# A change to a kernel

A Trainium2 kernel in raw Bass. Each change is traced through the code before it is run; then its result is given, and at the end why.

## The inputs

From the reference program:

~~~python
kernel_name = 'mk_seq_preln_d1_jaxref_r8_34bab7'
~~~

The reference program's inputs, by name, type and shape:

~~~text
L0_attn_x: float32 [2, 2048, 128]
L0_attn_in_W: float32 [128, 128]
L0_attn_in_b: float32 [128]
L0_attn_log_dt: float32 [128]
L0_attn_C: float32 [128, 32, 2]
L0_attn_log_A_real: float32 [128, 32]
L0_attn_A_imag: float32 [128, 32]
L0_attn_D_skip: float32 [128]
L0_attn_glu_W: float32 [256, 128]
L0_attn_glu_b: float32 [256]
L0_attn_out_W: float32 [128, 128]
L0_attn_out_b: float32 [128]
L0_ffn_router_w: float32 [128, 14]
L0_ffn_rms_w: float32 [14, 128]
L0_ffn_w1: float32 [14, 128, 256]
L0_ffn_w2: float32 [14, 256, 128]
L0_ffn_rms_w_s: float32 [2, 128]
L0_ffn_w1_s: float32 [2, 128, 256]
L0_ffn_w2_s: float32 [2, 256, 128]
~~~

## The kernel

This version passes the check below. Parts that the changes do not touch are left out, as marked.

~~~python
from contextlib import ExitStack
import numpy as np
import concourse.bass as bass
from concourse import mybir
F32 = mybir.dt.float32
U32 = mybir.dt.uint32
ALU = mybir.AluOpType
ACT = mybir.ActivationFunctionType
AX = mybir.AxisListType
P = 128
LN_EPS = 1e-5
RMS_EPS = 1.1920929e-07
# ... lines 13 to 19 left out
def build_kernel(nc, x, in_w, in_b, log_dt, c_par, log_a, a_imag, d_skip, glu_w, glu_b,
                 out_w, out_b, router_w, rms_w, w1, w2, rms_ws, w1s, w2s, out):
    B, L, D = x.shape
    N = a_imag.shape[1]
    NT = B * L // P
    NC = L // P
    NPAIR = D // 2
    NG, HG = 4, D // 4
    PG = HG // 2
    NX = D // 4
    E, ES, HID = w1.shape[0], w1s.shape[0], w1.shape[2]
    EA, HC = E + ES, HID // P
    TOKENS = B * L
    ROUTES = 2 * TOKENS
    STEP = 6
    NBLK = -(-(ROUTES // P + E - 1) // STEP) * STEP
    UNROLL = 2 * STEP
    LOOPS = (NBLK - STEP) // UNROLL
    LOADS = NBLK - STEP + UNROLL
    RB = TOKENS // P + 1
    NULL = E * RB
    NROW = (NULL + 1) * P
# ... lines 42 to 52 stand in the diff
        def sb(name, shape, dt=F32):
            return ctx.enter_context(nc.sbuf_tensor(name, shape, dt))
        def sem(name):
            return ctx.enter_context(nc.semaphore(name))
        bank = [ctx.enter_context(nc.psum_tensor(f"bank{i}", [P, 512], F32)) for i in range(8)]
        x_sb = sb("x_sb", [P, NT, D])
        xn = sb("xn", [P, NT, D])
# ... lines 60 to 63 left out
        area = sb("area", [P, 13312])
        v2_flat = v2[:].rearrange("p q s -> p (q s)")
# ... lines 66 to 79 left out
        y_sb = xn
        w1_sb = v1_flat[:, 4096:8192].rearrange("p (e m) -> p e m", e=EA)
        w2_sb = v1_flat[:, 0:4096].rearrange("p (e c d) -> p e c d", e=EA, c=HC)
        h0T = v2_flat[:, 0:4096]
# ... lines 84 to 97 stand in the diff
        exch = sb("exch", [P, P])
        srow = sb("srow", [P, 1])
        halfpi = sb("halfpi", [P, 1])
        mhalf = sb("mhalf", [P, NT])
        inb_bc = sb("inb_bc", [P, D])
        outb_bc = sb("outb_bc", [P, D])
        glub = sb("glub", [P, 2])
        dskip = sb("dskip", [HG, NG])
        wnat = v2[:, NPAIR - 4:NPAIR, :]
        wT = sb("wT", [P, 4, P])
# ... lines 108 to 131 left out
        stats = sb("stats", [P, NT, 6])
        mv = sb("mv", [P, NT, 2])
        ve = sb("ve", [P, NT])
        vars2 = sb("vars2", [P, CH, 2, 4])
# ... lines 136 to 149 stand in the diff
        rw = sb("rw", [P, E])
# ... lines 151 to 159 stand in the diff
        ptab = sb("ptab", [P, E], U32)
        xs_dram = nc.dram_tensor("xs_dram", [NROW, ROW], F32, kind="Internal")
        y_dram = nc.dram_tensor("y_dram", [ROUTES, D], F32, kind="Internal")
        ab_dram = nc.dram_tensor("ab_dram", [D, 2 * N], F32, kind="Internal")
        kp_dram = nc.dram_tensor("kp_dram", [D, 256], F32, kind="Internal")
# ... lines 165 to 170 left out
        dve_step = sem("dve_step")
# ... lines 172 to 174 left out
        abb_in = [sem(f"abb_in{g}") for g in range(NG)]
        abb_used = sem("abb_used")
        turns_ready = sem("turns_ready")
        psin_ready = sem("psin_ready")
        inv_ready = sem("inv_ready")
# ... lines 180 to 186 stand in the diff
        xn_act = sem("xn_act")
        wT_ps = sem("wT_ps")
        wT_ready = sem("wT_ready")
# ... lines 190 to 210 left out
        t0_ps = sem("t0_ps")
# ... lines 212 to 227 left out
        ew2_in = sem("ew2_in")
# ... lines 229 to 232 left out
        yT_ready = sem("yT_ready")
        ag_ps = sem("ag_ps")
        sg_ready = sem("sg_ready")
# ... lines 236 to 250 stand in the diff
        rank_ps = sem("rank_ps")
        pos_ready = sem("pos_ready")
        sh_ps = sem("sh_ps")
        sh_ready = sem("sh_ready")
        so_ps = sem("so_ps")
        so_added = sem("so_added")
        rows_out = sem("rows_out")
        xs_in = [sem(f"xs_in{z}") for z in range(UNROLL)]
# ... lines 259 to 359 left out
        def _(pool):
            g_ = nc.gpsimd
            steps = [0]
            def link(ins):
                steps[0] += 1
                ins.then_inc(pool_step, 1)
                pool.wait_ge(pool_step, steps[0])
# ... lines 367 to 439 left out
            g_.engine_nop().then_inc(q_ready, 1)
# ... lines 441 to 443 left out
            power(2)
            power(3)
# ... lines 446 to 461 stand in the diff
                link(g_.tensor_tensor(x_sb[:, rows], x_sb[:, rows], xn[:, rows], ALU.add))
                g_.tensor_tensor(x_sb[:, rows], x_sb[:, rows], outb_bc[:].unsqueeze(1).broadcast_to([P, 8, D]),
                                 ALU.add).then_inc(r0_ready, 1)
            pool.wait_ge(v1_dve, NG)
            pool.wait_ge(v1_pool, NG)
            g_.memset(area[:, 8192:12288], 0.0).then_inc(sbd_zero, 1)
            pool.wait_ge(scan_half, 1)
            for b in range(B):
                weigh_states(g_, link, b, 0, HALF).then_inc(mul_pool, 1)
# ... lines 471 to 503 stand in the diff
                                        in_=yb[:, z, :], in_offset=None, bounds_check=last_row,
                                        oob_is_err=False).then_inc(yb_out[z], 16)
# ... lines 506 to 508 left out
            with pool.Fori(0, LOOPS) as it:
                for z in range(UNROLL):
                    pool.wait_ge(yb_ready, it * UNROLL + (STEP + z + 1 + 2))
                    g_.sem_inc(pool_turn, 1)
                    send_block(z % STEP)
        @block.vector
        def _(dve):
            v = nc.vector
            steps = [0]
            def link(ins):
                steps[0] += 1
                ins.then_inc(dve_step, 1)
                dve.wait_ge(dve_step, steps[0])
# ... lines 522 to 666 left out
            for b in range(B):
                link(weigh_states(v, link, b, HALF, NC - 1))
                v.engine_nop().then_inc(mul_ready, 1)
            dve.wait_ge(sbd_zero, 1)
            for b in range(B):
                for k in (1, 3):
                    for r in range(2):
                        dst, src = state_copy(k, r, b, HALF, NC - 1)
                        last = v.tensor_copy(dst, src)
            last.then_inc(sbd_dve, 1)
            for i in range(1, 8, 2):
# ... lines 678 to 783 stand in the diff
            link(v.tensor_scalar(nb[0:1], nb[0:1], MAGIC, None, ALU.add))
            link(v.tensor_scalar(nb[0:1], nb[0:1], -MAGIC, None, ALU.add))
            link(v.tensor_tensor_scan(cnb[0:1], ones[0:1, 0:E], nb[0:1], 0.0, ALU.mult, ALU.add))
# ... lines 787 to 793 stand in the diff
            link(v.tensor_scalar(etab[0:1, :], esum[:, 0:NBLK + STEP], float(HID), None, ALU.mult))
# ... lines 795 to 801 stand in the diff
                r = dve.value_load(etab[0:1, bass.ds(at, 1)], min_val=0, max_val=(E - 1) * HID)
                v.tensor_copy(wc[:, z % STEP], v1_flat.rearrange("p (w m) -> p w m", w=2)[:, :, bass.ds(r, HID)]).then_inc(wc_ready, 1)
            dve.wait_ge(w1_ready, CH)
# ... lines 805 to 812 stand in the diff
                dve.wait_ge(yb_ps, n + 4)
                v.tensor_copy(ybi[:, z:z + 1].bitcast(U32), xs[:, row, D:D + 1].bitcast(U32))
# ... lines 815 to 819 left out
            with dve.Fori(0, LOOPS) as it:
# ... lines 821 to 826 stand in the diff
                link(v.tensor_tensor(x_sb[:, rows], x_sb[:, rows], yl[:, rows, 0:D], ALU.add))
                v.tensor_tensor(x_sb[:, rows], x_sb[:, rows], yl[:, rows, D:2 * D], ALU.add).then_inc(sum_ready, 1)
        @block.scalar
        def _(act):
            a = nc.scalar
            steps = [0]
            def link(ins):
                steps[0] += 1
                ins.then_inc(act_step, 1)
                act.wait_ge(act_step, steps[0])
# ... lines 837 to 844 left out
            act.dma_start(rw[:], router_w).then_inc(rms_in, 16)
            act.dma_start(dskip[:], d_skip.rearrange("(g p) -> p g", p=HG), allow_slow_non_contiguous=True).then_inc(b_in, 16)
            def evict_xnT(i):
# ... lines 848 to 850 left out
                a.copy(xnT[:, i % 2, :], bank[i % 2][:]).then_inc(xnT_ready, 1)
            act.wait_ge(const_ready, 1)
# ... lines 853 to 859 stand in the diff
                a.activation(mag[:, g].rearrange("p (h n) -> p h n", h=HG), abb[g][:, :, 0:N], ACT.Exp,
                             scale=srow[:, 0:1]).then_inc(mag_ready, 1)
            def sines(g):
                act.wait_ge(arg_ready, g + 1)
                a.activation(trig[:, g % 2, 1], trig[:, g % 2, 1], ACT.Sin, scale=TWO_PI)
                a.activation(trig[:, g % 2, 0], trig[:, g % 2, 0], ACT.Sin, scale=-TWO_PI,
                             bias=halfpi[:]).then_inc(trig_ready, 1)
# ... lines 867 to 879 left out
            def normalise_x(g):
                act.wait_ge(scaled, 1)
                for i in range(8 * g, 8 * g + 8):
                    last = a.activation(xn[:, i, :], x_sb[:, i, :], ACT.Identity, bias=nmr[:, i:i + 1],
                                        scale=rstd[:, i:i + 1])
# ... lines 885 to 924 left out
            for b in range(B):
                act.wait_ge(mul_ready, b + 1)
                for k in (0, 2):
                    for r in range(2):
                        dst, src = state_copy(k, r, b, HALF, NC - 1)
# ... lines 930 to 936 left out
            for c in range(HC):
                act.dma_start(w2_sb[:, 0:E, c], w2.rearrange("e (c p) d -> c p e d", c=HC)[c]).then_inc(ew2_in, 16)
                act.dma_start(w2_sb[:, E:EA, c], w2s.rearrange("e (c p) d -> c p e d", c=HC)[c]).then_inc(ew2_in, 16)
            act.wait_ge(t0_ps, 4)
# ... lines 941 to 943 left out
            for i in range(0, 8, 2):
                act.wait_ge(yq_ps, i + 1)
                a.copy(y_tiles(i), bank[i][:].rearrange("p (x k c) -> p c x k", x=4, k=4)).then_inc(y_ready, 1)
            def copy_yT(c):
                act.wait_ge(yT_ps, c + 1)
                if c >= 2:
                    act.wait_ge(ag_ps, c - 1)
                a.copy(yT[:, c % 2], bank[c % 2][:]).then_inc(yT_ready, 1)
            def gate_glu(c):
# ... lines 953 to 994 stand in the diff
                act.wait_ge(xt_ps, n + 1)
                act.wait_ge(hid_ps, n + 1)
                a.copy(xsT[:, z % 3], bank[z % 2][:, 0:P]).then_inc(xt_ready, 1)
            def silu(n, z):
                act.wait_ge(hid_ps, n + 4)
                act.wait_ge(yb_ps, n + 1)
                a.activation(act_sb[:, z % 3], bank[2 + z % 2][:, 0:HID], ACT.Silu).then_inc(act_ready, 1)
# ... lines 1002 to 1009 left out
            with act.Fori(0, LOOPS) as it:
# ... lines 1011 to 1016 stand in the diff
            pe.wait_ge(const_ready, 1)
# ... lines 1018 to 1021 left out
            tr(bank[5][:, 0:EA], rmsn[:], ident[0:EA, 0:EA]).then_inc(wT_ps, 1)
# ... lines 1023 to 1116 left out
            for i in range(8):
                pe.wait_ge(yq_ready, i + 1)
                for q in range(4):
                    last = tr(bank[i][:, P * q:P * q + P], yq[:, 512 * i + P * q:512 * i + P * q + P], ident[:])
                last.then_inc(yq_ps, 1)
# ... lines 1122 to 1136 stand in the diff
                pe.wait_ge(aT_ready, c + 1)
                if c:
                    pe.wait_ge(x2_ready, c)
                for q in range(4):
                    last = mm(bank[4][:, P * q:P * q + P], aT[:, c % 2, P * q:P * q + P], wT[:, 3, :], start=True, stop=True)
                last.then_inc(o_ps, 1)
            def turn_h0(c):
                pe.wait_ge(h0_ready, c + 1)
                if c:
                    pe.wait_ge(hT_ready, c)
                for q in range(4):
                    last = tr(bank[5][:, P * q:P * q + P], hx[:, 4 * c + q, 0, 0:D], ident[:])
# ... lines 1149 to 1212 stand in the diff
                tr(bank[z % 2][:, 0:P], xs[:, z % UNROLL, 0:D], ident[:]).then_inc(xt_ps, 1)
            def first_matrix(n, z):
# ... lines 1215 to 1237 left out
            with pe.Fori(0, LOOPS) as it:
                for z in range(UNROLL):
# ... lines 1240 to 1245 stand in the diff
def kernel(**inputs):
    import concourse.bacc as bacc
# ... lines 1248 to 1258 left out
~~~

## The check

Each version is built for the chip and then run in the instruction-level simulator with its race detector on. The run must end, and the outputs must be finite and agree with the reference within bounds. A version can fail by a data race, a semaphore race, a deadlock, NaN or inf, wrong values, a read of memory that it has not written, or a refusal by the build. The simulator fills memory that was never written with NaN and refuses most reads of bytes that still belong to an earlier tile.

## Change 1, to the kernel above

~~~diff
--- before.py
+++ after.py
@@ -42,11 +42,14 @@
     ROW = D + 2
     NOWHERE = 1 << 20
     CH = NT // 4
-    EARLY = 1
-    BATCH = [(0, 3 * CH // 8), (3 * CH // 8, CH)]
-    RANKS = 4 * E * BATCH[0][1]
+    TILES = 4
+    RSQRT_SEED = float(0x5F376908)
+    COUNTS = 64
+    SH_FIRST, SH_LOOP = 20, 2
+    SH_BANKS = (0, 2, 3, 4, 5, 1)
     T0_ORDER = (0, 1, 3, 2)
     HALF = NC // 2
+    assert SH_FIRST + SH_LOOP * LOOPS == NT
     assert (NBLK - STEP) % UNROLL == 0 and (B, L, D, N) == (2, 2048, 128, 32) and (E, ES, HID) == (14, 2, 256)
     ctx = ExitStack()
     with ctx:
@@ -84,14 +87,22 @@
         yT = v2_flat[:, 4096:5120].rearrange("p (z m) -> p z m", z=2)
         aT = v2_flat[:, 5120:6144].rearrange("p (z m) -> p z m", z=2)
         sg = v2_flat[:, 6144:7168].rearrange("p (z m) -> p z m", z=2)
+        ga = v2_flat[:, 7168:8192].rearrange("p (z m) -> p z m", z=2)
         hx = area[:, 0:NT * 2 * ROW].rearrange("p (i k c) -> p i k c", i=NT, k=2)
-        ysh = xn[:].rearrange("p i d -> p (i d)").rearrange("p (z e m) -> p z e m", z=2, e=ES * HC)
         u_flat = u[:].rearrange("p h c -> p (h c)")
-        rt = [u_flat[:, 448 * i:448 * i + 448] for i in range(9)]
+        lg, lgm, gt = [u_flat[:, 64 * i:64 * i + TILES * E].rearrange("p (i e) -> p i e", e=E) for i in range(3)]
+        oh, sel = [u_flat[:, 192 + 128 * i:192 + 128 * i + 2 * TILES * E].rearrange("p (k i e) -> p k i e", k=2, e=E)
+                   for i in range(2)]
+        seen, upto, first = [u_flat[:, 448 + 128 * i:448 + 128 * i + (TILES + 1) * E].rearrange("p (e i) -> p e i", e=E)
+                             for i in range(3)]
+        best = u_flat[:, 896:896 + 8 * TILES].rearrange("p (i n) -> p i n", i=TILES)
+        which = u_flat[:, 960:960 + 8 * TILES].bitcast(U32).rearrange("p (i n) -> p i n", i=TILES)
+        esum, bsum = [u_flat[0:1, 1024 + 128 * i:1024 + 128 * i + LOADS] for i in range(2)]
         xs = area[:, NT * 2 * ROW:NT * 2 * ROW + UNROLL * ROW].rearrange("p (z c) -> p z c", z=UNROLL)
-        xsT = v2_flat[:, 0:384].rearrange("p (z c) -> p z c", z=3)
-        act_sb = v2_flat[:, 384:1152].rearrange("p (z c) -> p z c", z=3)
-        yb = v2_flat[:, 1152:1152 + STEP * D].rearrange("p (z c) -> p z c", z=STEP)
+        xsT = area[:, 9880:10264].rearrange("p (z c) -> p z c", z=3)
+        act_sb = area[:, 10264:11032].rearrange("p (z c) -> p z c", z=3)
+        yb = area[:, 11032:11032 + STEP * D].rearrange("p (z c) -> p z c", z=STEP)
+        ysh = area[:, 11800:12824].rearrange("p (z e m) -> p z e m", z=2, e=ES * HC)
         wc = v2_flat[:, 5120:8192].rearrange("p (z w c) -> p z w c", z=STEP, w=2)
         yl = area[:, 0:8192].rearrange("p (i m) -> p i m", i=NT)
         ident = sb("ident", [P, P])
@@ -136,14 +147,15 @@
         root0 = sb("root0", [P, CH, 2, 4])
         roott = sb("roott", [P, CH, 2, 4])
         roots = sb("roots", [P, CH, 2, 4])
+        shift = sb("shift", [P, CH, 4])
+        glubh = sb("glubh", [P, 1])
         rs0 = sb("rs0", [P, NT])
         rs1 = sb("rs1", [P, NT])
         rstd = sb("rstd", [P, NT])
         nmr = sb("nmr", [P, NT])
         upper = sb("upper", [P, P])
         ones = sb("ones", [P, P])
-        rank_w = sb("rank_w", [P, 448])
-        first = sb("first", [P, NT * E])
+        iota_e = sb("iota_e", [P, E])
         region = sb("region", [P, E])
         blk = sb("blk", [P, LOADS])
         xinit = sb("xinit", [P, ROW])
@@ -151,9 +163,11 @@
         rmsn = sb("rmsn", [EA, P])
         rmsT = sb("rmsT", [P, EA])
         ybi = sb("ybi", [P, STEP])
-        col = [sb(f"col{i}", [P, NT]) for i in range(8)]
+        less = sb("less", [P, TILES])
+        e2 = sb("e2", [P, TILES])
+        total = sb("total", [P, TILES])
+        gsum = sb("gsum", [P, TILES])
         e14 = [sb(f"e14_{i}", [P, E]) for i in range(4)]
-        m12 = sb("m12", [P, NT, 2])
         pos = sb("pos", [P, 2, NT], U32)
         etab = sb("etab", [P, NBLK + STEP], U32)
         btab = sb("btab", [P, LOADS], U32)
@@ -180,7 +194,6 @@
         var_ready = sem("var_ready")
         rs_ready = sem("rs_ready")
         btab_ready = sem("btab_ready")
-        m12_zero = sem("m12_zero")
         pads_out = sem("pads_out")
         xn_ready = sem("xn_ready")
         scaled = sem("scaled")
@@ -236,15 +249,16 @@
         aT_ready = sem("aT_ready")
         o_ps = sem("o_ps")
         x2_ready = sem("x2_ready")
-        q2_ready = sem("q2_ready")
         scale_ready = sem("scale_ready")
+        ga_ready = sem("ga_ready")
         h0_ready = sem("h0_ready")
         ids_ready = sem("ids_ready")
         hx_ready = sem("hx_ready")
         hT_ps = sem("hT_ps")
         hT_ready = sem("hT_ready")
         r_ps = sem("r_ps")
-        rstd_ready = sem("rstd_ready")
+        count_ps = sem("count_ps")
+        iota_ready = sem("iota_ready")
         lg_ready = sem("lg_ready")
         ex_ready = sem("ex_ready")
         m_ready = sem("m_ready")
@@ -446,16 +460,11 @@
             link(g_.memset(ones[:], 1.0))
             link(g_.affine_select(out=upper[:], in_=ones[:], compare_op=ALU.is_gt, fill=0.0,
                                   base=0, pattern=[[1, P]], channel_multiplier=-1))
-            g_.iota(rank_w[:], pattern=[[0, NT], [-1, E]], base=E, channel_multiplier=0,
-                    allow_small_or_imprecise_dtypes=True)
+            g_.iota(iota_e[:], pattern=[[1, E]], base=0, channel_multiplier=0, allow_small_or_imprecise_dtypes=True)
             g_.iota(region[:], pattern=[[RB * P, E]], base=0, channel_multiplier=0,
                     allow_small_or_imprecise_dtypes=True)
             g_.iota(blk[:], pattern=[[1, LOADS]], base=0, channel_multiplier=0,
-                    allow_small_or_imprecise_dtypes=True)
-            g_.memset(m12[:], 0.0).then_inc(m12_zero, 1)
-            link(g_.memset(first[:], 1.0))
-            for lo, hi in BATCH:
-                link(g_.memset(first[:, 4 * E * lo:4 * E * hi].rearrange("p (e i) -> p e i", e=E)[:, :, 0:1], 0.0))
+                    allow_small_or_imprecise_dtypes=True).then_inc(iota_ready, 1)
             for g in range(4):
                 rows = slice(8 * g, 8 * g + 8)
                 pool.wait_ge(*((xn_ready, g + 1) if g < 3 else (xn_act, 1)))
@@ -471,33 +480,19 @@
             pool.wait_ge(yq_ps, 8)
             ids = hx[:, :, :, D:D + 1].bitcast(U32).rearrange("p i k o -> p i (k o)")
             g_.iota(ids, pattern=[[2 * P, NT], [1, 2]], base=0, channel_multiplier=2).then_inc(ids_ready, 1)
-            def send_rows(lo, hi):
-                for i in range(lo, hi):
+            pool.wait_ge(t0_ps, NG)
+            g_.iota(seen[:, :, 0], pattern=[[RB, E]], base=0, channel_multiplier=0, allow_small_or_imprecise_dtypes=True)
+            link(g_.memset(first, 1.0))
+            g_.memset(first[:, :, 0:1], 0.0).then_inc(iota_ready, 1)
+            pool.wait_ge(ids_ready, 1)
+            for c in range(CH):
+                pool.wait_ge(hx_ready, c + 1)
+                pool.wait_ge(pos_ready, c + 1)
+                for i in range(TILES * c, TILES * c + TILES):
                     for k in range(2):
                         pool.indirect_dma_start(out=xs_dram.ap(), out_offset=bass.IndirectOffsetOnAxis(ap=pos[:, k, i:i + 1], axis=0),
                                                 in_=hx[:, i, k, :], in_offset=None, bounds_check=NROW - 1,
                                                 oob_is_err=False).then_inc(rows_out, 16)
-            for c in range(CH):
-                if c == CH - 1:
-                    pool.wait_ge(ids_ready, 1)
-                    pool.wait_ge(hx_ready, BATCH[0][1])
-                    pool.wait_ge(pos_ready, 1)
-                    send_rows(0, EARLY)
-                pool.wait_ge(q2_ready, c + 1)
-                src, r0, tmp = vars2[:, c], root0[:, c], roott[:, c]
-                link(tt(r0, src, mhalf[:, 0:8].rearrange("p (a i) -> p a i", a=2), ALU.pow))
-                link(tt(tmp, r0, r0, ALU.mult))
-                link(tt(tmp, tmp, src, ALU.mult))
-                link(ts(tmp, tmp, -0.5, 1.5, ALU.mult, ALU.add))
-                link(tt(roots[:, c], r0, tmp, ALU.mult))
-                g_.engine_nop().then_inc(scale_ready, 1)
-                k = slice(4 * c, 4 * c + 4)
-                link(tt(rstd[:, k], roots[:, c, 0], roots[:, c, 1], ALU.mult))
-                tt(rstd[:, k], rstd[:, k], vars2[:, c, 0], ALU.mult).then_inc(rstd_ready, 1)
-            send_rows(EARLY, 4 * BATCH[0][1])
-            pool.wait_ge(hx_ready, CH)
-            pool.wait_ge(pos_ready, 2)
-            send_rows(4 * BATCH[1][0], NT)
             last_row = pool.to_reg(ROUTES - 1)
             def send_block(z):
                 pool.indirect_dma_start(out=y_dram.ap(), out_offset=bass.IndirectOffsetOnAxis(ap=ybi[:, z:z + 1].bitcast(U32), axis=0),
@@ -678,106 +673,145 @@
                 dve.wait_ge(yq_ps, i + 1)
                 v.tensor_copy(y_tiles(i), bank[i][:].rearrange("p (x k c) -> p c x k", x=4, k=4)).then_inc(y_dve, 1)
             def glu(c):
+                dve.wait_ge(ga_ready, c + 1)
                 dve.wait_ge(sg_ready, c + 1)
                 if c >= 2:
                     dve.wait_ge(o_ps, c - 1)
-                v.scalar_tensor_tensor(out=aT[:, c % 2], in0=bank[2][:], scalar=glub[:, 0:1], in1=sg[:, c % 2],
+                v.scalar_tensor_tensor(out=aT[:, c % 2], in0=sg[:, c % 2], scalar=1.0, in1=ga[:, c % 2],
                                        op0=ALU.add, op1=ALU.mult).then_inc(aT_ready, 1)
-            def residual(c):
-                rows = x_sb[:, 4 * c:4 * c + 4]
-                dve.wait_ge(o_ps, c + 1)
-                ins = v.tensor_tensor(rows, bank[4][:].rearrange("p (i d) -> p i d", i=4), rows, ALU.add)
-                link(ins)
-                v.engine_nop().then_inc(x2_ready, 1)
-                for i in range(4 * c, 4 * c + 4):
-                    last = v.bn_stats(stats[:, i, :], x_sb[:, i, :])
-                link(last)
-                for i in range(4 * c, 4 * c + 4):
-                    last = v.bn_aggr(mv[:, i, :], stats[:, i, :])
-                link(last)
-                v.tensor_scalar(vars2[:, c, 1], mv[:, 4 * c:4 * c + 4, 1], LN_EPS, None, ALU.add)
-                link(v.tensor_scalar(vars2[:, c, 0], mv[:, 4 * c:4 * c + 4, 1], 1.0 + RMS_EPS, RMS_EPS * LN_EPS,
-                                     ALU.mult, ALU.add))
-                v.engine_nop().then_inc(q2_ready, 1)
-            def normalise(c):
-                dve.wait_ge(scale_ready, c + 1)
-                for i in range(4 * c, 4 * c + 4):
-                    last = v.tensor_scalar(hx[:, i, 0, 0:D], x_sb[:, i, :], mv[:, i, 0:1], roots[:, c, 0, i - 4 * c:i - 4 * c + 1],
-                                           ALU.subtract, ALU.mult)
-                last.then_inc(h0_ready, 1)
-            def te(a):
-                return a.rearrange("p (i e) -> p i e", e=E)
-            def tb(a):
-                return a.unsqueeze(2).broadcast_to([P, a.shape[1], E])
-            ei = "p (e i) -> p e i"
+            def over_experts(a):
+                return a.unsqueeze(2).broadcast_to([P, TILES, E])
             after, nb, cnb, wgt = [x_[:] for x_ in e14]
-            def batch(b):
-                bt = slice(4 * BATCH[b][0], 4 * BATCH[b][1])
-                return bt, [a_[:, E * bt.start:E * bt.stop] for a_ in rt], [c_[:, bt] for c_ in col]
-            def choose_experts(b):
-                bt, (lg, gt, oh1, oh2, sc, p2, _, _, _), (mx, _, _, m2_, r1, _, _, _) = batch(b)
-                rank = rank_w[:, 0:E * (bt.stop - bt.start)]
-                dve.wait_ge(m12_zero, 1)
-                dve.wait_ge(r_ps, b + 1)
-                dve.wait_ge(rstd_ready, BATCH[b][1])
-                link(v.tensor_tensor(te(lg), te(bank[6 + b][:, 0:E * (bt.stop - bt.start)]), tb(rstd[:, bt]), ALU.mult))
-                link(v.tensor_reduce(mx, te(lg), AX.X, ALU.max))
-                def choose(best, values, out_):
-                    link(v.tensor_tensor(te(sc), te(values), tb(best), ALU.is_equal))
-                    link(v.tensor_tensor(sc, sc, rank, ALU.mult))
-                    link(v.tensor_reduce(r1, te(sc), AX.X, ALU.max))
-                    return v.tensor_tensor(te(out_), te(sc), tb(r1), ALU.is_equal)
-                link(choose(mx, lg, oh1))
-                link(v.scalar_tensor_tensor(out=p2, in0=oh1, scalar=-3e38, in1=lg, op0=ALU.mult, op1=ALU.add))
-                link(v.tensor_reduce(m2_, te(p2), AX.X, ALU.max))
-                link(choose(m2_, p2, oh2))
-                v.tensor_tensor(p2, oh1, oh2, ALU.add).then_inc(m_ready, 1)
-                v.tensor_tensor(te(lg), te(lg), tb(mx), ALU.subtract)
-                v.tensor_tensor(m12[:, bt, 1], m2_, mx, ALU.subtract).then_inc(lg_ready, 1)
-            def place_routes(b):
-                bt, (_, gt, oh1, oh2, _, _, cntT, incl, slot), (mx, z1, m1_, _, _, gs, _, _) = batch(b)
-                n = E * (bt.stop - bt.start)
-                dve.wait_ge(rank_ps, b + 1)
-                link(v.tensor_copy(cntT.rearrange(ei, e=E), te(bank[6 + b][:, 0:n]).rearrange("p i e -> p e i")))
-                link(v.tensor_tensor_scan(incl, first[:, E * bt.start:E * bt.stop], cntT, 0.0, ALU.mult, ALU.add))
-                before = region[:] if b == 0 else after
-                link(v.tensor_tensor(cntT, incl, cntT, ALU.subtract))
-                link(v.tensor_tensor(cntT.rearrange(ei, e=E), cntT.rearrange(ei, e=E), before.unsqueeze(2).broadcast_to([P, E, n // E]), ALU.add))
-                v.tensor_tensor(after, before, incl.rearrange(ei, e=E)[:, :, n // E - 1], ALU.add)
-                link(v.tensor_tensor(te(slot), te(bank[6][:, RANKS:RANKS + n]), cntT.rearrange(ei, e=E).rearrange("p e i -> p i e"), ALU.add))
-                link(v.tensor_tensor(oh1, oh1, slot, ALU.mult))
-                link(v.tensor_tensor(oh2, oh2, slot, ALU.mult))
-                v.tensor_reduce(mx, te(oh1), AX.X, ALU.add)
-                link(v.tensor_reduce(z1, te(oh2), AX.X, ALU.add))
-                v.tensor_copy(pos[:, 0, bt], mx)
-                link(v.tensor_copy(pos[:, 1, bt], z1))
-                dve.wait_ge(ex_ready, b + 1)
-                v.tensor_tensor(m1_, m12[:, bt, 0], m12[:, bt, 1], ALU.add)
-                link(v.tensor_reduce(z1, te(gt), AX.X, ALU.add))
-                link(v.scalar_tensor_tensor(out=gs, in0=z1, scalar=1e-9, in1=m1_, op0=ALU.mult, op1=ALU.add))
-                link(v.reciprocal(gs, gs))
-                for k in range(2):
-                    last = v.tensor_tensor(hx[:, bt, k, D + 1], m12[:, bt, k], gs, ALU.mult)
-                last.then_inc(pos_ready, 1)
+            def done(ins):
+                steps[0] += 1
+                ins.then_inc(dve_step, 1)
+                return steps[0]
+            def need(step):
+                dve.wait_ge(dve_step, step)
+            def chunk_step(c, r):
+                norm, routes = c < CH, r >= 0
+                if norm:
+                    k = slice(TILES * c, TILES * c + TILES)
+                    src, y0, tmp, root = vars2[:, c], root0[:, c], roott[:, c], roots[:, c]
+                if routes:
+                    kr = slice(TILES * r, TILES * r + TILES)
+                    dve.wait_ge(r_ps, r + 1)
+                    a = done(v.tensor_tensor(lg, bank[1][:, 0:TILES * E].rearrange("p (i e) -> p i e", e=E),
+                                             over_experts(rstd[:, kr]), ALU.mult))
+                    need(a)
+                    for i in range(TILES):
+                        last = v.max(best[:, i, :], lg[:, i, :])
+                    a = done(last)
+                if norm:
+                    dve.wait_ge(o_ps, c + 1)
+                    b = done(v.tensor_tensor(x_sb[:, k], bank[4][:].rearrange("p (i d) -> p i d", i=TILES), x_sb[:, k], ALU.add))
+                if routes:
+                    need(a)
+                    for i in range(TILES):
+                        last = v.max_index(which[:, i, :], best[:, i, :], lg[:, i, :])
+                    a = done(last)
+                if norm:
+                    need(b)
+                    for i in range(TILES * c, TILES * c + TILES):
+                        last = v.bn_stats(stats[:, i, :], x_sb[:, i, :])
+                    b = done(last)
+                    v.engine_nop().then_inc(x2_ready, 1)
+                if routes:
+                    if r:
+                        dve.wait_ge(ex_ready, r)
+                    v.tensor_tensor(less[:], best[:, :, 1], best[:, :, 0], ALU.subtract)
+                    v.tensor_tensor(lgm, lg, over_experts(best[:, :, 0]), ALU.subtract).then_inc(lg_ready, 1)
+                    need(a)
+                    chosen = which[:, :, 0:2].rearrange("p i k -> p k i").unsqueeze(3).broadcast_to([P, 2, TILES, E])
+                    a = done(v.tensor_tensor(oh, iota_e[:].unsqueeze(1).unsqueeze(1).broadcast_to([P, 2, TILES, E]), chosen,
+                                             ALU.is_equal))
+                if norm:
+                    need(b)
+                    for i in range(TILES * c, TILES * c + TILES):
+                        last = v.bn_aggr(mv[:, i, :], stats[:, i, :])
+                    b = done(last)
+                if routes:
+                    need(a)
+                    a = done(v.tensor_tensor(seen[:, :, 1:TILES + 1].rearrange("p e i -> p i e"), oh[:, 0], oh[:, 1], ALU.add))
+                if norm:
+                    need(b)
+                    v.tensor_scalar(vars2[:, c, 1], mv[:, k, 1], LN_EPS, None, ALU.add)
+                    b = done(v.tensor_scalar(vars2[:, c, 0], mv[:, k, 1], 1.0 + RMS_EPS, RMS_EPS * LN_EPS, ALU.mult, ALU.add))
+                if routes:
+                    need(a)
+                    a = done(v.tensor_tensor_scan(upto.rearrange("p e i -> p (e i)"), first.rearrange("p e i -> p (e i)"),
+                                                  seen.rearrange("p e i -> p (e i)"), 0.0, ALU.mult, ALU.add))
+                if norm:
+                    need(b)
+                    b = done(v.tensor_scalar(y0.bitcast(U32), src.bitcast(U32), -0.5, RSQRT_SEED, ALU.mult, ALU.add))
+                if routes:
+                    need(a)
+                    v.tensor_copy(seen[:, :, 0], upto[:, :, TILES]).then_inc(m_ready, 1)
+                if norm:
+                    need(b)
+                    b = done(v.scalar_tensor_tensor(out=tmp, in0=src, scalar=-0.703952253, in1=y0, op0=ALU.mult, op1=ALU.mult))
+                    need(b)
+                    b = done(v.tensor_tensor(tmp, tmp, y0, ALU.mult))
+                    need(b)
+                    b = done(v.scalar_tensor_tensor(out=y0, in0=tmp, scalar=1.68191391, in1=y0, op0=ALU.add, op1=ALU.mult))
+                if routes:
+                    dve.wait_ge(rank_ps, r + 1)
+                    slot = bank[7][:, 0:TILES * E].rearrange("p (i e) -> p i e", e=E).unsqueeze(1).broadcast_to([P, 2, TILES, E])
+                    a = done(v.tensor_tensor(sel, oh, slot, ALU.mult))
+                if norm:
+                    need(b)
+                    b = done(v.tensor_tensor(tmp, src, y0, ALU.mult))
+                if routes:
+                    need(a)
+                    with nc.allow_low_precision(reason="the sums are whole numbers"):
+                        v.tensor_reduce(pos[:, :, kr], sel, AX.X, ALU.add)
+                if norm:
+                    need(b)
+                    b = done(v.tensor_tensor(tmp, tmp, y0, ALU.mult))
+                if routes:
+                    dve.wait_ge(ex_ready, r + 1)
+                    a = done(v.tensor_reduce(total[:], gt, AX.X, ALU.add))
+                if norm:
+                    need(b)
+                    b = done(v.tensor_scalar(root, tmp, 0.375, -1.25, ALU.mult, ALU.add))
+                if routes:
+                    need(a)
+                    a = done(v.scalar_tensor_tensor(out=gsum[:], in0=total[:], scalar=1e-9, in1=e2[:], op0=ALU.mult, op1=ALU.add))
+                if norm:
+                    need(b)
+                    b = done(v.tensor_tensor(root, root, tmp, ALU.mult))
+                if routes:
+                    need(a)
+                    a = done(v.tensor_scalar(gsum[:], gsum[:], 1.0, None, ALU.add))
+                if norm:
+                    need(b)
+                    b = done(v.scalar_tensor_tensor(out=root, in0=root, scalar=1.875, in1=y0, op0=ALU.add, op1=ALU.mult))
+                if routes:
+                    need(a)
+                    a = done(v.reciprocal(hx[:, kr, 0, D + 1], gsum[:]))
+                if norm:
+                    need(b)
+                    v.scalar_tensor_tensor(out=shift[:, c], in0=mv[:, k, 0], scalar=-1.0, in1=root[:, 0],
+                                           op0=ALU.mult, op1=ALU.mult).then_inc(scale_ready, 1)
+                    b = done(v.tensor_tensor(rstd[:, k], root[:, 0], root[:, 1], ALU.mult))
+                if routes:
+                    need(a)
+                    v.tensor_tensor(hx[:, kr, 1, D + 1], hx[:, kr, 0, D + 1], e2[:], ALU.mult).then_inc(pos_ready, 1)
+                if norm:
+                    need(b)
+                    need(done(v.tensor_tensor(rstd[:, k], rstd[:, k], src[:, 0], ALU.mult)))
             dve.wait_ge(yq_ps, 8)
-            for i in range(CH + 2):
+            dve.wait_ge(iota_ready, 2)
+            for i in range(CH + 1):
                 if i < CH:
                     glu(i)
-                if 0 <= i - 1 < CH:
-                    residual(i - 1)
-                if 0 <= i - 2 < CH:
-                    normalise(i - 2)
-                if i == CH - 2:
-                    choose_experts(0)
-                if i == CH - 1:
-                    place_routes(0)
-            def add_shared(c):
-                dve.wait_ge(so_ps, c + 1)
-                rows = x_sb[:, 4 * c:4 * c + 4]
-                v.tensor_tensor(rows, bank[4 + c % 2][:].rearrange("p (i d) -> p i d", i=4), rows,
-                                ALU.add).then_inc(so_added, 1)
-            choose_experts(1)
-            place_routes(1)
+                chunk_step(i, i - 1)
+            def add_shared(u_, from_bank):
+                dve.wait_ge(so_ps, u_ + 1)
+                row = x_sb[:, bass.ds(u_, 1), :].rearrange("p i d -> p (i d)")
+                v.tensor_tensor(row, bank[from_bank][:, 0:D], row, ALU.add).then_inc(so_added, 1)
+            dve.wait_ge(count_ps, 1)
+            link(v.tensor_copy(after[0:1], bank[7][0:1, COUNTS:COUNTS + E]))
             v.tensor_copy(ptab[0:1], after[0:1])
             link(v.tensor_tensor(nb[0:1], after[0:1], region[0:1], ALU.subtract))
             link(v.tensor_scalar(nb[0:1], nb[0:1], 1.0 / P, (P - 1) / P - 0.5 + 1.0 / (2 * P), ALU.mult, ALU.add))
@@ -787,7 +821,6 @@
             link(v.tensor_scalar(wgt[0:1], nb[0:1], -1.0, float(RB), ALU.mult, ALU.add))
             link(v.tensor_scalar(wgt[0:1, E - 1:E], nb[0:1, E - 1:E], 0.0, float(2 * NULL), ALU.mult, ALU.add))
             ended = v2_flat[0:1, 5120:5120 + LOADS * E].rearrange("p (b e) -> p b e", e=E)
-            esum, bsum = rt[4][0:1, 0:LOADS], rt[5][0:1, 0:LOADS]
             link(v.tensor_tensor(ended, cnb[0:1].unsqueeze(1).broadcast_to([1, LOADS, E]),
                                  blk[0:1, :].unsqueeze(2).broadcast_to([1, LOADS, E]), ALU.is_le))
             link(v.tensor_reduce(esum, ended[:, :, 0:E - 1], AX.X, ALU.add))
@@ -795,7 +828,8 @@
             link(v.tensor_tensor(ended, ended, wgt[0:1].unsqueeze(1).broadcast_to([1, LOADS, E]), ALU.mult))
             link(v.tensor_reduce(bsum, ended, AX.X, ALU.add))
             link(v.tensor_tensor(bsum, bsum, blk[0:1, :], ALU.add))
-            v.tensor_scalar(btab[0:1, :], bsum, float(NULL), None, ALU.min).then_inc(btab_ready, 1)
+            link(v.tensor_scalar(btab[0:1, :], bsum, float(NULL), None, ALU.min))
+            v.engine_nop().then_inc(btab_ready, 1)
             dve.wait_ge(o_ps, CH)
             v.engine_nop().then_inc(yb_ready, 2)
             def fetch_weights(at, z):
@@ -805,8 +839,8 @@
             dve.wait_ge(ew2_in, 16 * 2 * HC)
             for z in range(STEP - 1):
                 fetch_weights(z, z)
-            for c in range(CH):
-                add_shared(c)
+            for u_ in range(SH_FIRST):
+                add_shared(u_, SH_BANKS[u_ % len(SH_BANKS)])
             def finish_block(n, z):
                 row = z % UNROLL
                 z = z % STEP
@@ -821,6 +855,8 @@
                 for z in range(UNROLL):
                     dve.wait_ge(yb_out[z % STEP], it * (16 * UNROLL // STEP) + 16 * (1 + z // STEP))
                     finish_block(it * UNROLL + (STEP + z), STEP + z)
+                    if z % (UNROLL // SH_LOOP) == 4:
+                        add_shared(it * SH_LOOP + (SH_FIRST + z // (UNROLL // SH_LOOP)), 7)
             for c in range(CH):
                 rows = slice(4 * c, 4 * c + 4)
                 dve.wait_ge(y_in[c], 16)
@@ -853,7 +889,8 @@
             act.wait_ge(ab_ready, 1)
             a.activation(mag128[:], ab[:, 0, :], ACT.Exp, scale=float(P))
             act.wait_ge(wT_ps, 1)
-            a.copy(wT[:].rearrange("p c m -> p (c m)"), bank[4][:]).then_inc(wT_ready, 1)
+            a.copy(wT[:, 0:3].rearrange("p c m -> p (c m)"), bank[4][:, 0:3 * P])
+            a.activation(wT[:, 3], bank[4][:, 3 * P:4 * P], ACT.Copy, scale=0.5).then_inc(wT_ready, 1)
             a.copy(rmsT[:], bank[5][:, 0:EA]).then_inc(rms_ready, 1)
             def magnitude(g):
                 act.wait_ge(abb_in[g], 16)
@@ -953,42 +990,52 @@
                 act.wait_ge(ag_ps, c + 1)
                 if c >= 2:
                     act.wait_ge(aT_ready, c - 1)
-                a.activation(sg[:, c % 2], bank[3][:], ACT.Sigmoid, bias=glub[:, 1:2]).then_inc(sg_ready, 1)
-            def exp_logits(b):
-                act.wait_ge(m12_zero, 1)
-                act.wait_ge(lg_ready, b + 1)
-                lo, hi = 4 * BATCH[b][0], 4 * BATCH[b][1]
-                chosen = m12[:, lo:hi].rearrange("p i k -> p (i k)")
-                a.activation(chosen, chosen, ACT.Exp)
-                a.activation(rt[1][:, E * lo:E * hi], rt[0][:, E * lo:E * hi], ACT.Exp).then_inc(ex_ready, 1)
+                a.activation(ga[:, c % 2], bank[2][:], ACT.Identity, bias=glub[:, 0:1]).then_inc(ga_ready, 1)
+                a.activation(sg[:, c % 2], bank[3][:], ACT.Tanh, bias=glubh[:], scale=0.5).then_inc(sg_ready, 1)
+            def normalise(c):
+                act.wait_ge(scale_ready, c + 1)
+                k = slice(4 * c, 4 * c + 4)
+                for i in range(4):
+                    last = a.activation(hx[:, 4 * c + i, 0, 0:D], x_sb[:, 4 * c + i, :], ACT.Identity,
+                                        bias=shift[:, c, i:i + 1], scale=roots[:, c, 0, i:i + 1])
+                last.then_inc(h0_ready, 1)
+                act.wait_ge(h0_ready, c + 1)
+                a.copy(hx[:, k, 1, 0:D], hx[:, k, 0, 0:D]).then_inc(hx_ready, 1)
+            def copy_h0T(c):
+                act.wait_ge(hT_ps, c + 1)
+                a.copy(h0T[:, 512 * c:512 * c + 512], bank[5][:]).then_inc(hT_ready, 1)
+            def exp_logits(c):
+                act.wait_ge(lg_ready, c + 1)
+                if c:
+                    act.wait_ge(pos_ready, c)
+                a.activation(e2[:], less[:], ACT.Exp)
+                a.activation(gt, lgm, ACT.Exp).then_inc(ex_ready, 1)
             copy_yT(0)
-            for i in range(CH + 3):
+            link(a.activation(glubh[:], glub[:, 1:2], ACT.Copy, scale=0.5))
+            gate_glu(0)
+            copy_yT(1)
+            for i in range(CH + 1):
+                if i + 1 < CH:
+                    gate_glu(i + 1)
+                if i + 2 < CH:
+                    copy_yT(i + 2)
+                if i:
+                    exp_logits(i - 1)
                 if i < CH:
-                    gate_glu(i)
-                if i + 1 < CH:
-                    copy_yT(i + 1)
-                if 0 <= i - 3 < CH:
-                    c = i - 3
-                    k = slice(4 * c, 4 * c + 4)
-                    act.wait_ge(h0_ready, c + 1)
-                    a.copy(hx[:, k, 1, 0:D], hx[:, k, 0, 0:D]).then_inc(hx_ready, 1)
-                    act.wait_ge(hT_ps, c + 1)
-                    a.copy(h0T[:, 512 * c:512 * c + 512], bank[5][:]).then_inc(hT_ready, 1)
-                if i == CH - 1:
-                    exp_logits(0)
-                if i < CH:
+                    normalise(i)
+                    copy_h0T(i)
                     if i == 0:
                         act.wait_ge(ew_in, 32)
                     for e in range(EA // CH * i, EA // CH * (i + 1)):
                         last = a.activation(w1_sb[:, e, :], w1_sb[:, e, :], ACT.Copy, scale=rmsT[:, e:e + 1])
                     last.then_inc(w1_ready, 1)
-            exp_logits(1)
-            for c in range(CH):
-                for e in range(ES * HC):
-                    act.wait_ge(sh_ps, 4 * c + e + 1)
-                    if c >= 2 and e == 0:
-                        act.wait_ge(so_ps, c - 1)
-                    a.activation(ysh[:, c % 2, e], bank[e][:], ACT.Silu).then_inc(sh_ready, 1)
+            def silu_shared(u_, z):
+                act.wait_ge(sh_ps, u_ + 1)
+                a.activation(ysh[:, z % 2].rearrange("p e m -> p (e m)"), bank[6][:], ACT.Silu).then_inc(sh_ready, 1)
+            for u_ in range(SH_FIRST):
+                if u_ >= 2:
+                    act.wait_ge(so_ps, u_ - 1)
+                silu_shared(u_, u_)
             a.nop().then_inc(xt_ready, 2)
             a.nop().then_inc(act_ready, 2)
             def copy_xsT(n, z):
@@ -1011,6 +1058,10 @@
                 for z in range(UNROLL):
                     copy_xsT(it * UNROLL + (STEP + z + 3), z + 3)
                     silu(it * UNROLL + (STEP + z + 2), z + 2)
+                    if z % (UNROLL // SH_LOOP) == 1:
+                        j = z // (UNROLL // SH_LOOP)
+                        act.wait_ge(so_ps, it * SH_LOOP + (SH_FIRST + j - 1))
+                        silu_shared(it * SH_LOOP + (SH_FIRST + j), j)
         @block.tensor
         def _(pe):
             mm, tr = nc.tensor.matmul, nc.tensor.transpose
@@ -1122,15 +1173,16 @@
             pe.wait_ge(y_ready, 4)
             pe.wait_ge(y_dve, 4)
             def turn_y(c):
-                if c >= 2:
-                    pe.wait_ge(yT_ready, c - 1)
+                if c:
+                    pe.wait_ge(yT_ready, c)
                 for q in range(4):
-                    last = tr(bank[c % 2][:, P * q:P * q + P], y_sb[:, 4 * c + q, :], ident[:])
+                    last = tr(bank[0][:, P * q:P * q + P], y_sb[:, 4 * c + q, :], ident[:])
                 last.then_inc(yT_ps, 1)
             def glu_products(c):
                 pe.wait_ge(yT_ready, c + 1)
                 if c:
-                    pe.wait_ge(aT_ready, c)
+                    pe.wait_ge(ga_ready, c)
+                    pe.wait_ge(sg_ready, c)
                 mm(bank[2][:], wT[:, 1, :], yT[:, c % 2], start=True, stop=True)
                 mm(bank[3][:], wT[:, 2, :], yT[:, c % 2], start=True, stop=True).then_inc(ag_ps, 1)
             def project_out(c):
@@ -1149,64 +1201,60 @@
                 last.then_inc(hT_ps, 1)
             def route(c):
                 pe.wait_ge(hT_ready, c + 1)
-                b = int(c >= BATCH[0][1])
-                for i in range(4 * c, 4 * c + 4):
-                    at = E * (i - 4 * BATCH[b][0])
-                    last = mm(bank[6 + b][:, at:at + E], h0T[:, P * i:P * i + P], rw[:], start=True, stop=True)
-                if c + 1 == BATCH[b][1]:
-                    last.then_inc(r_ps, 1)
-            def count_routes(b):
-                lo, hi = 4 * E * BATCH[b][0], 4 * E * BATCH[b][1]
-                pe.wait_ge(m_ready, b + 1)
-                if b:
-                    pe.wait_ge(pos_ready, b)
-                mm(bank[6 + b][:, 0:hi - lo], ones[:], rt[5][:, lo:hi], start=True, stop=True)
-                mm(bank[6][:, RANKS:RANKS + hi - lo], upper[:], rt[5][:, lo:hi], start=True, stop=True).then_inc(rank_ps, 1)
+                if c:
+                    pe.wait_ge(lg_ready, c)
+                for i in range(TILES):
+                    at = P * (TILES * c + i)
+                    last = mm(bank[1][:, E * i:E * i + E], h0T[:, at:at + P], rw[:], start=True, stop=True)
+                last.then_inc(r_ps, 1)
+            def count_routes(c):
+                pe.wait_ge(m_ready, c + 1)
+                if c:
+                    pe.wait_ge(pos_ready, c)
+                here = bank[7][:, 0:TILES * E]
+                mm(here, upper[:], seen[:, :, 1:TILES + 1].rearrange("p e i -> p i e"), start=True, stop=False)
+                mm(here, ones[:], upto[:, :, 0:TILES].rearrange("p e i -> p i e"), start=False, stop=True).then_inc(rank_ps, 1)
             turn_y(0)
-            for i in range(CH + 4):
+            glu_products(0)
+            turn_y(1)
+            for i in range(CH + 1):
                 if i < CH:
-                    glu_products(i)
+                    project_out(i)
                 if i + 1 < CH:
-                    turn_y(i + 1)
-                if 0 <= i - 1 < CH:
-                    project_out(i - 1)
-                if i == CH - 1:
-                    count_routes(0)
-                if 0 <= i - 3 < CH:
-                    turn_h0(i - 3)
-                if 0 <= i - 4 < CH:
-                    route(i - 4)
-            def shared_in(c):
+                    glu_products(i + 1)
+                if i:
+                    count_routes(i - 1)
+                if i + 2 < CH:
+                    turn_y(i + 2)
+                if i < CH:
+                    turn_h0(i)
+                    route(i)
+            mm(bank[7][:, COUNTS:COUNTS + E], ones[:], upto[:, :, TILES], start=True, stop=True).then_inc(count_ps, 1)
+            def shared_in(u_):
+                pe.wait_ge(sh_ready, u_)
                 for e in range(ES * HC):
-                    if c:
-                        pe.wait_ge(sh_ready, 4 * c - 4 + e + 1)
-                    mm(bank[e][:], w1_sb[:, E + e // HC, P * (e % HC):P * (e % HC) + P], h0T[:, 512 * c:512 * c + 512],
-                       start=True, stop=True).then_inc(sh_ps, 1)
-            def shared_out(c):
-                pe.wait_ge(sh_ready, 4 * c + 4)
-                if c == 0:
-                    pe.wait_ge(ew2_in, 16 * 2 * HC)
-                    pe.wait_ge(x2_ready, CH)
-                if c >= 2:
-                    pe.wait_ge(so_added, c - 1)
-                for q in range(4):
-                    for e in range(ES * HC):
-                        last = mm(bank[4 + c % 2][:, P * q:P * q + P], ysh[:, c % 2, e, P * q:P * q + P],
-                                  w2_sb[:, E + e // HC, e % HC, :], start=(e == 0), stop=(e == ES * HC - 1))
+                    last = mm(bank[6][:, P * e:P * e + P], w1_sb[:, E + e // HC, P * (e % HC):P * (e % HC) + P],
+                              h0T[:, bass.ds(u_ * P, P)], start=True, stop=True)
+                last.then_inc(sh_ps, 1)
+            def shared_out(u_, z, to_bank):
+                pe.wait_ge(sh_ready, u_ + 1)
+                for e in range(ES * HC):
+                    last = mm(bank[to_bank][:, 0:D], ysh[:, z % 2, e, :],
+                              w2_sb[:, E + e // HC, e % HC, :], start=(e == 0), stop=(e == ES * HC - 1))
                 last.then_inc(so_ps, 1)
             pe.wait_ge(w1_ready, CH)
+            pe.wait_ge(ew2_in, 16 * 2 * HC)
+            pe.wait_ge(x2_ready, CH)
             shared_in(0)
-            count_routes(1)
-            shared_in(1)
-            shared_out(0)
-            for c in range(1, CH):
-                if c + 1 < CH:
-                    shared_in(c + 1)
-                shared_out(c)
+            for u_ in range(SH_FIRST):
+                if u_ + 1 < SH_FIRST:
+                    shared_in(u_ + 1)
+                if u_ >= len(SH_BANKS):
+                    pe.wait_ge(so_added, u_ + 1 - len(SH_BANKS))
+                shared_out(u_, u_, SH_BANKS[u_ % len(SH_BANKS)])
             pe.nop().then_inc(hid_ps, 3)
             pe.nop().then_inc(yb_ps, 3)
-            pe.wait_ge(sh_ready, 4 * CH)
-            pe.wait_ge(so_added, CH)
+            pe.wait_ge(so_added, SH_FIRST)
             def turn_rows(n, loads, z):
                 pe.wait_ge(xs_in[z % UNROLL], loads)
                 pe.wait_ge(xt_ready, n + 1)
@@ -1240,6 +1288,12 @@
                     turn_rows(it * UNROLL + (STEP + z + 3), it * 16 + 16 * (1 + (STEP + z + 3) // UNROLL), STEP + z + 3)
                     first_matrix(it * UNROLL + (STEP + z + 2), z + 2)
                     second_matrix(it * UNROLL + (STEP + z), z)
+                    j = z // (UNROLL // SH_LOOP)
+                    if z % (UNROLL // SH_LOOP) == 0:
+                        shared_in(it * SH_LOOP + (SH_FIRST + j))
+                    if z % (UNROLL // SH_LOOP) == 3:
+                        pe.wait_ge(so_added, it * SH_LOOP + (SH_FIRST + j))
+                        shared_out(it * SH_LOOP + (SH_FIRST + j), j, 7)
 _INS = ['L0_attn_x', 'L0_attn_in_W', 'L0_attn_in_b', 'L0_attn_log_dt', 'L0_attn_C', 'L0_attn_log_A_real',
         'L0_attn_A_imag', 'L0_attn_D_skip', 'L0_attn_glu_W', 'L0_attn_glu_b', 'L0_attn_out_W', 'L0_attn_out_b',
         'L0_ffn_router_w', 'L0_ffn_rms_w', 'L0_ffn_w1', 'L0_ffn_w2', 'L0_ffn_rms_w_s', 'L0_ffn_w1_s', 'L0_ffn_w2_s']
~~~

### Trace

Step 1. The hunks in order.
- Constants: BATCH, EARLY and RANKS go. TILES=4, RSQRT_SEED, COUNTS=64, SH_FIRST=20, SH_LOOP=2 and SH_BANKS come in, with an assert.
- Buffers: `ga` takes v2_flat 7168:8192, small router views go into `u_flat`, and xsT, act_sb, yb and ysh move to `area` 9880:12824.
- Allocations: shift, glubh, iota_e, less, e2, total and gsum are new. rank_w, first, col and m12 go.
- Semaphores: m12_zero, q2_ready and rstd_ready go. ga_ready, count_ps and iota_ready come in.
- Pool: iotas for iota_e, seen and first. The pow chain goes, and rows are sent per chunk.
- DVE: glu takes tanh form, `chunk_step` interleaves normalising with routing, and add_shared works per tile.
- ACT: wT[:,3] is halved, Tanh replaces Sigmoid, normalise moves here, and silu_shared reads bank 6.
- PE: turn_y uses bank 0 only, route uses bank 1, count_routes uses bank 7, and shared products use bank 6 and SH_BANKS, with the tail in the loop.

Step 2. Constants. ROUTES=8192 gives 64+13=77, so NBLK=78, LOOPS=72/12=6 and LOADS=84. 20+2*6=32=NT, so the assert holds and CH=8.

Step 3. Do the area views overlap? hx ends at 32*2*130=8320 and xs at 9880. xsT runs to 10264, act_sb to 11032, yb to 11800 and ysh to 12824, below 13312. In u_flat, oh is 192:304, sel 320:432, seen 448:518, upto 576:646, first 704:774, best 896:928, which 960:992, esum 1024:1108 and bsum 1152:1236. The old views reached 4032. All are disjoint.

Step 4. `ended` covers v2_flat 5120:6296, over aT and part of sg. Its DVE write follows the `o_ps` wait of 8 in chunk_step(7, 6), and sg is read only by DVE. h0T at 0:4096 is no longer overlaid, which the late `shared_in` needs. That closes the reuse.

Step 5. Are seen and first written before use? Pool writes seen[:,:,0]=33e and first=1, then 0 in column 0, and the last write increments iota_ready to 2. DVE has `dve.wait_ge(iota_ready, 2)` before its first chunk. Both increments come from Pool in order, so the value 2 has one meaning.

Step 6. Slot arithmetic. The scan restarts where first is 0, so upto[e,i] = 33e plus this partition's earlier counts. `ones` sums 128 partitions: 33*128*e plus all earlier tiles. `upper` adds the lower partitions of the same tile. The first matmul has start=True and the second start=False on the same 56 columns, which is the accumulation the Trainium skill's PSUM page describes. The slots are unique and the counts correct.

Step 7. Reciprocal root. The seed 0x5F376908 gives about 1/sqrt(x) within 3.5 percent, yet the coefficients 1.68191391 and 0.703952253 centre the result near 0.978. The range is about 0.961 to 0.990. The cubic correction leaves about 0.31*e^3 with e up to 0.077, near 1.4e-4. That is a small relative scale error, common to a whole token, so it cannot reorder the logits. It is not decisive.

Step 8. Tanh form. sigmoid(z)=0.5(1+tanh(z/2)). glubh is half the bias, scale=0.5, glu computes (sg+1)*ga, and wT[:,3] carries the 0.5. This agrees algebraically.

Step 9. The yT path. PE now writes
`last = tr(bank[0][:, P * q:P * q + P], y_sb[:, 4 * c + q, :], ident[:])` for every c. Who reads it? ACT's copy_yT stands in the printed kernel between hunks and is not changed: `a.copy(yT[:, c % 2], bank[c % 2][:]).then_inc(yT_ready, 1)`. The hunk before it shifts line numbers by 37 at its end (853 to 889 plus one added line), and the next starts at 953 against 990, again 37. So no unseen edit lies between.
- c=0: PE fills bank 0 and ACT reads bank 0. Right.
- c=1: PE fills bank 0 again after yT_ready 1. ACT waits for yT_ps 2 and reads bank 1, which holds the transposes of yq block 1 from `tr(bank[i]...)`.
- c=3: ACT reads bank 1, now with route(0) logits in columns 0:56 and yq remains elsewhere.
- c=7: the same with route(4) logits.
All four odd chunks, 16 of 32 token tiles, feed the GLU with data that is not their y. Nothing later replaces it: glu_products(c) uses `yT[:, c % 2]`, then aT, project_out, and the residual in x_sb.

Step 10. Does that read race, which would rank earlier? For c=1 the bank-1 read precedes hT_ready 1 in ACT order, and route(0) waits for that. For c=3, yT_ps 4 comes on PE after route(0) and after count_routes(0), which waited for m_ready 1, issued by DVE after its bank-1 logit read. So PE's write and DVE's read are both ordered before ACT's read. route(1) waits for hT_ready 2, which ACT gives after copy_yT(3). The DVE read of block 1 logits follows r_ps 2. The pattern repeats for c=5 with m_ready 3 and hT_ready 4, and for c=7. The read is ordered. Bank 1 was fully written by the yq transposes, so it is neither unwritten nor NaN.

Step 11. Can the chunk loop hang? At i=0: project_out(0) needs aT_ready 1 from glu(0), whose ga and sg come from gate_glu(0) before the loop. glu_products(1) needs yT_ready 2, also before the loop. turn_y(2) then releases copy_yT(2), DVE gives scale_ready 1, ACT gives h0_ready 1 and hT_ready 1, and route(0) gives r_ps 1. At i=1: x2_ready 1 has come, count_routes(0) gets m_ready 1, turn_y(3) releases ACT, and exp_logits(0) gives ex_ready 1. In the last trip i=8, count_routes(7) meets m_ready 8. No cycle.

Step 12. Bank 7 and less/e2. count_routes(c) waits for pos_ready c, after the slot read of c-1. exp_logits(c) waits for pos_ready c before overwriting e2, and DVE waits for ex_ready r before less. These close.

Step 13. Shared tail. In the first trip z=0, shared_in(20) waits for sh_ready 20. ACT at z=1 waits for so_ps 19 and writes ysh slot 0. PE at z=3 waits for so_added 20 and fills bank 7, and DVE adds at z=4. In the last trip the tiles are 30 and 31. Counts agree. The banks of second_matrix lie in left-out lines, so that meeting is not judged.

Step 14. Weighing. The certain fault is step 9: the producer moved to bank 0 while the consumer still alternates between banks 0 and 1. Its accesses are ordered, initialised and finite, so the run should end with half the tokens given a wrong attention branch, and with routing and experts computed from it. The seed mismatch is minor beside it. The forecast is finite outputs that miss the reference.

Verdict before the run: it gives wrong values (chance of passing: 4 in 100).

### Result

The version failed with a data race.

~~~text
PsumBankConflict: PSUM bank conflict (core 0): DVE READ(bank7) and the earlier PE WRITE(bank7) both use PSUM bank 7, partitions 0-31, and nothing orders them: the earlier instruction is PE instruction #648 and engine DVE is only synchronized with PE instructions through #647.
Prior Instruction I-4396 :  PE Matmult out=[dt.float32@bank7_set+64:[[512, 128], [1, 14]]] in=[dt.float32@u_set+580:[[4096, 128], [5, 14]], dt.float32@ones_set:[[128, 128], [1, 128]]] start_tensor_calc=True stop_tensor_calc=True tile_size=(128, 128) tile_position=(0, 0)  update:S[count_ps]++1
Current Instruction I-2300 : DVE TensorTensor wait:S[rank_ps]>=8 out=[dt.float32@u_set+320:[[4096, 128], [1, 112]]] in=[dt.float32@u_set+192:[[4096, 128], [1, 112]], dt.float32@bank7_set:[[512, 128], [0, 2], [1, 56]]] op=AluOpType.mult  update:S[dve_step]++1
~~~

## Trying a fix

The message sets PE instruction #648, the `count_ps` matmul into bank 7 at column 64, against the DVE product `oh * slot` that waits for `rank_ps` 8, which is chunk_step(8, 7). DVE knows PE only through #647, the last matmul of count_routes(7). The change lets the count matmul follow with no wait after `m_ready` 8, which DVE signals before its slot read. Columns 0:56 and 64:78 differ, but the bank is shared. PE needs proof that the read is over; `pos_ready` 8 comes after it, and count_routes already uses that semaphore so. Moving COUNTS to another bank would need a new ordering there. Separately, step 9 found that `copy_yT` still alternates banks while `turn_y` fills only bank 0; the reader must use bank 0.

~~~diff
--- before.py
+++ after.py
@@ -986,5 +986,5 @@
                 if c >= 2:
                     act.wait_ge(ag_ps, c - 1)
-                a.copy(yT[:, c % 2], bank[c % 2][:]).then_inc(yT_ready, 1)
+                a.copy(yT[:, c % 2], bank[0][:]).then_inc(yT_ready, 1)
             def gate_glu(c):
                 act.wait_ge(ag_ps, c + 1)
@@ -1230,4 +1230,5 @@
                     turn_h0(i)
                     route(i)
+            pe.wait_ge(pos_ready, CH)
             mm(bank[7][:, COUNTS:COUNTS + E], ones[:], upto[:, :, TILES], start=True, stop=True).then_inc(count_ps, 1)
             def shared_in(u_):
~~~

The eighth `pos_ready` follows the last slot read and needs only `rank_ps` 8 and `ex_ready` 8, neither of which depends on the count matmul, so no cycle forms. Reading bank 0 matches `turn_y`, whose wait for `yT_ready` c protects each refill. The seed error of step 7 stays small. The remaining risk is a hidden conflict in the shared tail, where banks 6 and 7 meet left-out expert code, or a tight bound on values. Chance of passing: 77 in 100.

The patched version passed the check.

The run confirms the two edits together; neither was tested alone, and the patched version was not run on a chip. The added wait cures the race and gives up overlap of the count matmul with the last routing steps. The forecast does not name `dve.wait_ge(r_ps, r + 1)`, which also precedes `pos_ready`; PE gives `rank_ps` 8 only after `r_ps` 8, so that wait adds no cycle. Bank 1 is another place, its logit read already covered by `m_ready`, but `shared_out(5)` would then need ordering.

## Why change 1 failed

The deciding rule is on the PSUM page of the Trainium skill: TensorE and VectorE must be ordered per bank and 32-partition quadrant, whatever the columns. Before the change, `count_routes(1)` waited for `pos_ready` 1, after batch 0's reads, and no separate count matmul followed it.

The second fault has a plainer rule: a reader must name the bank that its producer filled. Before the change `turn_y` and `copy_yT` both used `bank[c % 2]`.

On a chip. If the two accesses to bank 7 overlap in time, the page reports PSUM_COLLISION and wrong data for colliding reads even at disjoint columns, so the read could return wrong slots. How often the two overlap in time is not run.

The trace in hindsight. Step 12 went wrong. It closed bank 7 with "count_routes(c) waits for pos_ready c, after the slot read of c-1", which covers only the matmuls inside `count_routes`. No step traced the waits of the matmul added after the loop. Step 11 stopped at "count_routes(7) meets m_ready 8", just short of it, and the `count_ps` wait on DVE orders only the later copy of the totals. Step 1 also lists `first` among the iotas, but `memset` calls write it; nothing turned on that.

Step 14 therefore ranked step 9 first. Step 9's tracing of the odd chunks agrees with the code, but its wrong values were never run alone, since the race stopped the first check and the patched version mends both. The seed mismatch of step 7 stays in the patched version, which passed; that bears out "not decisive" for this check.

To carry over. When a change adds a matmul into unused columns of a PSUM bank, look for a wait that orders it against each read or write by another engine of that bank in the same partition quadrants, whichever comes first, especially just after a loop whose next trip would have carried that wait.
